# Graph network over 3125 nodes and 103125 destination-sorted edges

A Trainium2 kernel in raw Bass, and a series of changes to it. Each change is traced through the code, then its result is given.

Vector counts node degrees with PE histograms, derives each node's first edge row in `rowI`, and sets `flagI` to 1 only if the edges are sorted, no degree exceeds 64 and no block of 128 nodes starts above its row bound; `choose` then sends an engine into `rows` or `general`. In `rows`, Pool gathers `p_tab` rows by source in 51 chunks of 2048 edges into four `PG` buffers, SP stores them to `p_flat`, and `slots` loads 64 consecutive rows per node into `GB[par]`, block by block. Vector's `logits` consumes each block, while one-hot strips built through Vector, PE and Activation are stored to `strips` from `SB[0]` in `stream` and from `SB[1]`, which is `TB`. Five aggregation passes multiply strips by node tables in PSUM and collect the sums in `AGG`. Counting semaphores such as `p_got`, `p_put`, `blk_got`, `blk_used`, `idx_set`, `strip_put` and `dve_step` order the engines and DMAs.

## The inputs

The reference program's inputs, by name, type and shape:

~~~text
x: float32 [3125, 128]
src: int32 [103125]
dst: int32 [103125]
edge_type_200: int32 [103125]
edge_weight: float32 [103125]
L0_gnn_W_self: float32 [128, 128]
L0_gnn_b_self: float32 [128]
L0_gnn_W_nb: float32 [128, 128]
L0_gnn_b_nb: float32 [128]
L0_gnn_gamma: float32 [128]
L0_gnn_beta: float32 [128]
L1_gnn_mlp_w1: float32 [256, 64]
L1_gnn_mlp_b1: float32 [64]
L1_gnn_mlp_w2: float32 [64, 1]
L1_gnn_mlp_b2: float32 [1]
L1_gnn_conv_w: float32 [128, 128]
L1_gnn_conv_b: float32 [128]
L2_gnn_rel_emb: float32 [200, 128]
L2_gnn_W_lin: float32 [128, 128]
L2_gnn_W_attn: float32 [1, 128]
~~~

## The kernel

This version passes the check below. Parts that the changes do not touch are left out, as marked.

~~~python
from contextlib import ExitStack
import concourse.bass as bass
from concourse import mybir
F32 = mybir.dt.float32
BF16 = mybir.dt.bfloat16
I32 = mybir.dt.int32
ALU = mybir.AluOpType
ACT = mybir.ActivationFunctionType
AX = mybir.AxisListType
P = 128
N = 3125
F = 128
HID = 64
NREL = 200
E = 103125
B = (N + P - 1) // P
SLOT = 64
NG = -(-B // 4)
PB = (B + 1) // 2
BE = 2 * PB
CW = 16
CPB = P // CW
NCH = PB * CPB
HP, HT = 125, 825
HTP = 832
GT = 16
GC = -(-(E + SLOT) // (P * GT))
EP = GC * P * GT
ST = EP // P
AW = F + 4
AR = B * P + P
B2 = 2 * B
VN = B + 2
LN_EPS = 1e-5
EPS = 1e-9
BIG = 1e30
def build(nc, x, src, dst, etype, eweight, w_self, b_self, w_nb, b_nb, gamma, beta,
          w1, b1, w2, b2, conv_w, conv_b, rel, w_lin_t, w_attn, out):
    ctx = ExitStack()
    with ctx:
        def sb(name, shape, dt=F32):
            return ctx.enter_context(nc.sbuf_tensor(name, shape, dt))
        def sem(name):
            return ctx.enter_context(nc.semaphore(name))
        X = sb("X", [P, B, F])
        Hn = sb("Hn", [P, B, F])
        TB = sb("TB", [P, B, F])
        AGG = sb("AGG", [P, BE, F])
        STR = sb("STR", [P, 2, 2, B, P])
# ... lines 50 to 52 left out
        STC = stream[:, 0:B2 * P].bitcast(BF16).rearrange("p (a x d) -> p a x d", a=2, x=B2)
        TB3 = stream[:, B2 * P:B2 * P + 3 * B * F // 2].bitcast(BF16).rearrange("p (b w f) -> p b w f", w=3, f=F)
        inT = stream[:, 2 * B * F:2 * B * F + 4 * 4 * P].rearrange("p (a n) -> p a n", a=4)
        GB = [stream[:, i * SLOT * HID:(i + 1) * SLOT * HID] for i in range(2)]
        SB = [t.bitcast(BF16).rearrange("p (x d) -> p x d", d=P) for t in
              (stream[:, 2 * SLOT * HID:2 * SLOT * HID + B2 * P // 2], TB[:].rearrange("p b f -> p (b f)"))]
        aggf = AGG[:].rearrange("p b f -> p (b f)")
        QB = aggf[:, 0:B * HID].rearrange("p (b f) -> p b f", f=HID)
        BC = [stream[:, i * 1024:(i + 1) * 1024].bitcast(BF16) for i in range(4)]
# ... lines 62 to 73 left out
        LO = [sb(f"LO{i}", [P, P, CW], BF16) for i in range(4)]
        HM = [sb(f"HM{i}", [P, B2, CW], BF16) for i in range(2)]
        HW = [sb(f"HW{i}", [P, 3, B2, CW], BF16) for i in range(2)]
        HH = [HW[i // 2][:, i % 2, 0:B, :] for i in range(4)]
        VP = sb("VP", [P, VN, CW])
        free = 2 * SLOT * HID + B2 * P // 2
        PG = [t.rearrange("p (t f) -> p t f", f=HID) for t in
              (LO[2][:].rearrange("p a b -> p (a b)").bitcast(F32), LO[3][:].rearrange("p a b -> p (a b)").bitcast(F32),
               stream[:, free:free + GT * HID], aggf[:, B * HID:B * HID + GT * HID])]
        LS = [LO[i][:].rearrange("p a b -> p (a b)") for i in range(4)]
# ... lines 84 to 123 left out
        c2 = sb("c2", [P, BE])
        c3 = sb("c3", [P, BE])
        c4 = sb("c4", [P, BE])
        flagI = sb("flagI", [1, 1], I32)
        bad = sb("bad", [P, 4])
        dinv = sb("dinv", [P, B])
        dis = sb("dis", [P, B])
        stab = sb("stab", [P, 3, B], BF16)
        rtab = sb("rtab", [P, 3, 2], BF16)
        rcol = sb("rcol", [P, 2])
        idxA = sb("idxA", [P, GC, GT], I32)
        idxS = [sb(f"idxS{i}", [P, GT], I32) for i in range(4)]
        idxB = [sb(f"idxB{i}", [P, 1], I32) for i in range(2)]
        ZW = EP * HID // P // GT
        zrow = stream[:, 2 * B * F:2 * B * F + ZW]
        zero_l = sb("zero_l", [1, P], BF16)[:]
        zero_r = sb("zero_r", [1, B], BF16)[:]
        bank = [ctx.enter_context(nc.psum_tensor(f"bank{i}", [P, 512], F32)) for i in range(8)]
        gsrc, gdst, gtyp = (t[:].bitcast(I32)[:, 0:ST] for t in (loT, hiT, thT))
        gdstF, gwF, gew = (t.bitcast(F32)[:, 0:ST] for t in (wT[0], wT[2], mT[:]))
        gadj = wT[1].bitcast(I32)[:, 0:ST]
        LOf = [LO[i][:].rearrange("p a b -> p (a b)").bitcast(F32) for i in range(4)]
        gA, gB, gM, gMx = (LOf[0][:, i * P:(i + 1) * P] for i in range(4))
        gG, gO = LOf[1][:, 0:AW], LOf[1][:, AW:2 * AW]
        gPQ = LOf[1][:, 2 * AW:2 * AW + 2 * HID]
        gLow = LOf[2][:, 0:P]
        gc = LOf[2][:, P:P + 16]
        gi = LOf[2][:, P + 16:P + 20].bitcast(I32)
        zeros = stream[:, 0:AR * AW // P]
        p_tab = nc.dram_tensor("p_tab", (B * P, HID), F32).ap()
        p_flat = nc.dram_tensor("p_flat", (EP, HID), F32).ap()
        lo_dram = nc.dram_tensor("lo_dram", (PB, P, P), BF16).ap()
        tl_dram = nc.dram_tensor("tl_dram", (PB, P, P), BF16).ap()
        q_tab = nc.dram_tensor("q_tab", (B * P, HID), F32).ap()
        tab = nc.dram_tensor("tab", (B * P, F), F32).ap()
        acc = nc.dram_tensor("acc", (AR, AW), F32).ap()
        seg = nc.dram_tensor("seg", (AR, 1), F32).ap()
        s_tab = nc.dram_tensor("s_tab", (B * P, 1), F32).ap()
        r_tab = nc.dram_tensor("r_tab", (2 * P, 1), F32).ap()
        strips = nc.dram_tensor("strips", (PB, P, B2 * P), BF16).ap()
        x_loaded = sem("x_loaded")
        dst_loaded = sem("dst_loaded")
        w_loaded = sem("w_loaded")
        idx_loaded = sem("idx_loaded")
        const_made = sem("const_made")
        dve_step = sem("dve_step")
        zeros_made = sem("zeros_made")
        flat_zeroed = sem("flat_zeroed")
        hist_full = sem("hist_full")
        hist_used = sem("hist_used")
        hist_done = sem("hist_done")
        deg_ready = sem("deg_ready")
        prefix_done = sem("prefix_done")
        row_ready = sem("row_ready")
        src_rows = sem("src_rows")
        ew_rows = sem("ew_rows")
        typ_rows = sem("typ_rows")
        tin_ready = sem("tin_ready")
        tout_ready = sem("tout_ready")
        tout_used = sem("tout_used")
# ... lines 184 to 235 left out
        CHUNKS_BEFORE = [0, 2 * NCH, 3 * NCH, None, None]
        def choose(eng, rows, general):
            eng.wait_ge(flag_ready, 1)
            flag = eng.value_load(flagI[0:1, 0:1])
            with eng.If(flag == 1):
                rows()
            with eng.Else():
                general()
        @block.sync
        def _(sp):
            sp.dma_start(dstS[0:HP, 0:HT], dst[0:E, :].rearrange("(p t) o -> p (t o)", p=HP)).then_inc(dst_loaded, 16)
            sp.dma_start(dnext[0:HP, :], dst[1:E + 1, :].rearrange("(p t) o -> p (t o)", p=HP)).then_inc(dst_loaded, 16)
            sp.dma_start(X[:], x_v).then_inc(x_loaded, 16)
            for t, a in ((wself_s[:], w_self), (wnb_s[:], w_nb), (w1_s[:, 0:HID], w1[0:F, :]),
                         (w1_s[:, HID:2 * HID], w1[F:2 * F, :]), (conv_s[:], conv_w), (wlin_s[:], w_lin_t),
                         (bias0[:, 0, :], b_self.broadcast_to([P, F])), (bias0[:, 1, :], b_nb.broadcast_to([P, F])),
                         (bias1[:, HID:2 * HID], b1.broadcast_to([P, HID])), (biasc[:], conv_b.broadcast_to([P, F])),
                         (gam_s[:], gamma.broadcast_to([P, F])), (bet_s[:], beta.broadcast_to([P, F])),
                         (wat_s[:], w_attn.broadcast_to([P, F])), (w2_s[:], w2.broadcast_to([P, HID])),
                         (b2_s[:], b2.broadcast_to([P, 1])), (rel_s[:, 0, :], rel[0:P, :]),
                         (rel_s[0:NREL - P, 1, :], rel[P:NREL, :])):
                sp.dma_start(t, a).then_inc(w_loaded, 16)
            sp.wait_ge(zeros_made, 3)
            sp.dma_start(p_flat.rearrange("(p k n) f -> p k (n f)", p=P, k=GT),
                         zrow[:, None, :].broadcast_to([P, GT, ZW])).then_inc(flat_zeroed, 16)
            sp.dma_start(idxA[:], src[0:EP, 0:1].rearrange("(c p t) o -> p c (t o)", p=P, t=GT)).then_inc(idx_loaded, 16)
            def rows():
                sp.wait_ge(lo_ready, 1)
                sp.dma_start(lo_dram.rearrange("k d e -> d k e"), bfE.rearrange("p (k q) s -> p k (q s)", q=2)).then_inc(lo_stored, 16)
                sp.wait_ge(lo_ready, 2)
                sp.dma_start(tl_dram.rearrange("k d e -> d k e"), bfT.rearrange("p (k q) s -> p k (q s)", q=2)).then_inc(lo_stored, 16)
                sp.wait_ge(p_ready, 1)
                sp.dma_start(p_tab.rearrange("(b p) f -> p b f", p=P), T1[:, :, 0:HID]).then_inc(p_stored, 16)
                flat = p_flat.rearrange("(c p t) f -> c p (t f)", p=P, t=GT)
                def put(c, u, k):
                    sp.wait_ge(p_got[u], k)
                    sp.dma_start(flat[bass.ds(c, 1), :, :].rearrange("c p f -> p (c f)"),
                                 PG[u].rearrange("p t f -> p (t f)")).then_inc(p_put[u], 16)
                sp.wait_ge(flat_zeroed, 16)
                with sp.Fori(0, GC // 4) as i:
                    for u in range(4):
                        put(i * 4 + u, u, i * (16 * GT) + 16 * GT)
                for c in range(GC // 4 * 4, GC):
                    put(c, c % 4, 16 * GT * (c // 4 + 1))
                sp.wait_ge(s_ready, 1)
                lod = lo_dram.rearrange("k (c d) e -> (k c) (d e)", d=CW)
                tld = tl_dram.rearrange("k (c d) e -> (k c) (d e)", d=CW)
                def broadcast(c, u):
                    sp.dma_start(BC[2 * u], lod[bass.ds(c, 1), :].broadcast_to([P, CW * P])).then_inc(bc_got[2 * u], 16)
                    sp.dma_start(BC[2 * u + 1], tld[bass.ds(c, 1), :].broadcast_to([P, CW * P])).then_inc(bc_got[2 * u + 1], 16)
                for u in range(2):
                    broadcast(u, u)
                with sp.Fori(1, NCH // 2) as i:
                    for u in range(2):
                        sp.wait_ge(bc_hot, i * 2 + (u - 1))
                        broadcast(i * 2 + u, u)
                def fetch(g, k, par, first):
                    if not first:
                        sp.wait_ge(spmm_done, k + (g * PB - 1))
                    sp.dma_start(STC[:, par].rearrange("p x d -> p (x d)"),
                                 strips[bass.ds(k, 1)].rearrange("k p n -> p (k n)")).then_inc(strip_got[par], 16)
                sp.wait_ge(strip_put[0], 16 * (PB - PB // 2))
                sp.wait_ge(strip_put[1], 16 * (PB // 2))
                for g in (3, 4):
                    if g == 3:
                        sp.wait_ge(pass_in, g + 1)
                    else:
                        sp.wait_ge(spmm_done, g * PB)
                    fetch(g, 0, 0, True)
                    fetch(g, 1, 1, True)
                    with sp.Fori(1, PB // 2) as m:
                        fetch(g, m * 2, 0, False)
                        fetch(g, m * 2 + 1, 1, False)
                    fetch(g, PB - 1, 0, False)
            def general():
# ... lines 311 to 314 left out
                def sums(g):
                    sp.wait_ge(g_pass_in, g + 1)
                    sp.dma_start(tab.rearrange("(b p) f -> p b f", p=P), TB[:]).then_inc(g_tab_set, 16)
                    sp.dma_start(acc.rearrange("(p k) f -> p (k f)", p=P), zeros).then_inc(g_tab_set, 16)
                    sp.wait_ge(tile_sems[f"pass{g}"]["added"], 16 * ST)
# ... lines 320 to 329 left out
                with nc.allow_non_contiguous_dma(reason="columns of the look-ups"):
                    sp.dma_start(s_tab.rearrange("(b p) o -> p (b o)", p=P), c3[:, 0:B]).then_inc(g_col_set, 16)
                    sp.dma_start(r_tab.rearrange("(b p) o -> p (b o)", p=P), rcol[:]).then_inc(g_col_set, 16)
                sums(3)
# ... lines 334 to 340 left out
        def _(pool):
# ... lines 342 to 354 left out
            def rows():
                pool.wait_ge(row_ready, 1)
                for arr, dstt, s in ((src, srcE, src_rows), (eweight, ewE, ew_rows), (etype, typE, typ_rows)):
                    for b in range(B):
                        pool.indirect_dma_start(out=dstt[:, b, :], out_offset=None, in_=arr,
                                                in_offset=bass.IndirectOffsetOnAxis(ap=rowI[:, b:b + 1], axis=0)).then_inc(s, 16)
                pool.wait_ge(idx_loaded, 16)
                pool.wait_ge(p_stored, 16)
                def gather(c, u, k, put):
                    if put is not None:
                        pool.wait_ge(p_put[u], put)
                    pool.tensor_copy(idxS[u][:], idxA[:, bass.ds(c, 1), :].rearrange("p c t -> p (c t)")).then_inc(idx_set, 1)
                    pool.wait_ge(idx_set, k)
                    pool.nop(nofuse=True)
                    for t in range(GT):
                        pool.indirect_dma_start(out=PG[u][:, t, :], out_offset=None, in_=p_tab,
                                                in_offset=bass.IndirectOffsetOnAxis(ap=idxS[u][:, t:t + 1], axis=0)).then_inc(p_got[u], 16)
                def slots(b, par, k, used, puts):
                    if used is not None:
                        pool.wait_ge(blk_used, used)
                    pool.tensor_copy(idxB[par][:], rowI[:, bass.ds(b, 1)]).then_inc(idx_set, 1)
                    pool.wait_ge(idx_set, k)
                    for u, n in puts:
                        pool.wait_ge(p_put[u], n)
                    pool.nop(nofuse=True)
                    pool.indirect_dma_start(out=GB[par], out_offset=None, in_=p_flat,
                                            in_offset=bass.IndirectOffsetOnAxis(ap=idxB[par][:], axis=0)).then_inc(blk_got[par], 16)
                def four(m, first, last=False):
                    k = m * 6 + 4
                    gather(m * 4 + 4, 0, k + 1, m * 16 + 16)
                    gather(m * 4 + 5, 1, k + 2, m * 16 + 16)
                    slots(m * 2, 0, k + 3, None if first else m * 2 - 1,
                          [(u, m * 16 + 16) for u in range(4)])
                    gather(m * 4 + 6, 2, k + 4, m * 16 + 16)
                    if not last:
                        gather(m * 4 + 7, 3, k + 5, m * 16 + 16)
                    slots(m * 2 + 1, 1, k + (5 if last else 6), None if first else m * 2,
                          [(u, m * 16 + 32) for u in (0, 1)])
                for u in range(4):
                    gather(u, u, u + 1, None)
                pool.wait_ge(q_saved, 1)
                m4 = GC // 4 - 1
                four(0, True)
                with pool.Fori(1, m4) as m:
                    four(m, False)
                four(m4, False, True)
                slots(B - 1, 0, 6 * m4 + 10, B - 2, [(u, 16 * (m4 + 2)) for u in range(3)])
            def general():
                def gate():
                    pool.nop(nofuse=True)
                def gather(o, t, i, s):
                    pool.indirect_dma_start(out=o, out_offset=None, in_=t,
                                            in_offset=bass.IndirectOffsetOnAxis(ap=gi[:, i:i + 1], axis=0)).then_inc(s, 16)
                pool.affine_select(out=gLow, in_=ones[:], compare_op=ALU.is_gt, fill=0.0,
                                   base=0, pattern=[[-1, P]], channel_multiplier=1).then_inc(g_low, 1)
                s = tile_sems["first"]
                pool.wait_ge(g_seg_set, 16)
                with pool.Fori(0, ST) as t:
                    pool.wait_ge(s["staged"], t + 1)
                    gate()
                    gather(gc[:, 0:1], seg, 0, s["got"])
                    pool.wait_ge(s["ready"], t + 1)
                    gate()
# ... lines 418 to 454 left out
        def _(act):
# ... lines 456 to 473 left out
            def mlp_and_strips():
                def half(k, par, q, stored, gelu=True):
                    if q == 0 and stored is not None:
                        act.wait_ge(strip_put[par], stored)
                    for c in range(4 * q, 4 * q + 4):
                        save_chunk(k, c, SB[par], NCH)
# ... lines 480 to 482 left out
                    if q == 1:
                        act.wait_ge(chunk_saved, k * CPB + (NCH + CPB))
                        act.dma_start(strips[bass.ds(k, 1)].rearrange("k p n -> p (k n)"),
                                      SB[par].rearrange("p x d -> p (x d)")).then_inc(strip_put[par], 16)
                for par in range(2):
                    half(par, par, 0, None)
# ... lines 489 to 495 left out
            def one_pass(g):
                c0, k0 = CHUNKS_BEFORE[g], g * PB
                def chunks(k, par, first):
                    for c in range(CPB):
                        if c == 0 and not first:
                            act.wait_ge(spmm_done, k + (k0 - 1))
                        save_chunk(k, c, STR[:, par].rearrange("p q h d -> p (q h) d"), c0)
                def agg(k, par):
                    act.wait_ge(spmm_done, k + (k0 + 1))
                    act.copy(AGG[:, bass.ds(k * 2, 2), :], bank[4 + par][:, 0:2 * F].rearrange("p (q f) -> p q f", q=2)).then_inc(agg_saved, 1)
                if g >= 3:
                    with act.Fori(0, PB // 2) as m:
                        agg(m * 2, 0)
                        agg(m * 2 + 1, 1)
                    agg(PB - 1, 0)
                    return
                chunks(0, 0, True)
                chunks(1, 1, True)
                agg(0, 0)
                chunks(2, 0, False)
                agg(1, 1)
                with act.Fori(1, (PB - 1) // 2) as m:
                    chunks(m * 2 + 1, 1, False)
                    agg(m * 2, 0)
                    chunks(m * 2 + 2, 0, False)
                    agg(m * 2 + 1, 1)
                agg(PB - 1, 0)
            column(c2[:, 0:B], c1[:, 0:B], ACT.Sqrt)
            def rows():
                column(wE, wE, ACT.Exp)
                one_pass(0)
                column(c2[:, 0:B], c1[:, 0:B], ACT.Sqrt)
                transposed(2)
                column(c2[:, 0:B], c1[:, 0:B], ACT.Sqrt)
                column(c2[:, 0:B], c1[:, 0:B], ACT.Sqrt)
                column(c2[:, 0:B], c1[:, 0:B], ACT.Sqrt)
                transposed(1)
                mlp_and_strips()
                column(wE[:, 0:B, :], wE[:, 0:B, :], ACT.Sigmoid, bias=b2_s[:, 0:1])
                column(c2[:, 0:B], c1[:, 0:B], ACT.Sqrt)
                one_pass(1)
                transposed(1)
                column(c2[:, 0:B], c1[:, 0:B], ACT.Sqrt)
                column(rT[:], rT[:], ACT.Sigmoid)
                one_pass(2)
                transposed(1)
                column(c2[:, 0:B], c1[:, 0:B], ACT.Sqrt)
                column(c2[:, 0:B], c1[:, 0:B], ACT.Sqrt)
                one_pass(3)
                one_pass(4)
# ... lines 546 to 567 left out
            def afresh():
                cols[0], turned[0] = start
                general()
            choose(act, rows, afresh)
        @block.tensor
        def _(pe):
            pe.wait_ge(const_made, 6)
            pe.wait_ge(zeros_made, 2)
            pe.matmul(bank[0][:, 0:B], zero_l, zero_r, start=True, stop=False, skip_group_check=True)
            with pe.Fori(0, HTP // CW // 4) as i:
                for u in range(4):
# ... lines 579 to 582 left out
                    m.then_inc(hist_used, 1)
            pe.matmul(bank[0][:, 0:B], zero_l, zero_r, start=False, stop=True, skip_group_check=True).then_inc(hist_done, 1)
            pe.wait_ge(deg_ready, 1)
            pe.matmul(bank[1][:, 0:B], upper[:], deg[:, 0:B], start=True, stop=True)
            pe.matmul(bank[1][:, 32:32 + B], ones[:], deg[:, 0:B], start=True, stop=True).then_inc(prefix_done, 1)
            pe.wait_ge(bad_ready, 1)
            pe.matmul(bank[2][:, 0:1], ones[:], bad[:, 0:1], start=True, stop=True).then_inc(bad_summed, 1)
            turns = [0]
            def turn(t):
# ... lines 592 to 600 left out
            def linear(pairs):
# ... lines 602 to 627 left out
                lins[2] += NG
            def build_chunk(k, c, c0, parts, first):
                pe.wait_ge(hot_full, k * CPB + (c0 + c + 1))
                if not first:
# ... lines 632 to 638 left out
            def one_pass(g):
                c0, k0, parts = CHUNKS_BEFORE[g], g * PB, 3
                pe.wait_ge(pass_in, g + 1)
                def step(par, q, h):
                    o = bank[4 + par][:, q * F:(q + 1) * F]
                    if g < 3:
                        return pe.matmul(o, STR[:, par, q, h, :], TB[:, h, :], start=(h == 0), stop=(h == B - 1))
                    for w in range(3):
                        m = pe.matmul(o, STC[:, par, q * B + h, :], TB3[:, h, w, :],
                                      start=(h == 0 and w == 0), stop=(h == B - 1 and w == 2))
                    return m
                def product(k, par, first, some=range(B2)):
                    if some[0] == 0:
                        pe.wait_ge(chunk_saved, k * CPB + (c0 + CPB))
                        if not first:
                            pe.wait_ge(agg_saved, k + (k0 - 1))
                    for x in some:
                        m = step(par, x // B, x % B)
                    if some[-1] == B2 - 1:
                        m.then_inc(spmm_done, 1)
                def pair(k, par, first, before, first_sums):
                    for c in range(CPB):
                        build_chunk(k, c, c0, parts, first and c < 2)
                        if before:
                            product(k - 1, 1 - par, first_sums, range(B2 * c // CPB, B2 * (c + 1) // CPB))
                if g >= 3:
                    def hop(k, par, got, first):
                        pe.wait_ge(strip_got[par], got)
                        if not first:
                            pe.wait_ge(agg_saved, k + (k0 - 1))
                        for x in range(B2):
                            m = step(par, x // B, x % B)
                        m.then_inc(spmm_done, 1)
                    g0, g1 = (0, 0) if g == 3 else (16 * (PB - PB // 2), 16 * (PB // 2))
                    hop(0, 0, g0 + 16, True)
                    hop(1, 1, g1 + 16, True)
                    with pe.Fori(1, PB // 2) as m:
                        hop(m * 2, 0, m * 16 + (g0 + 16), False)
                        hop(m * 2 + 1, 1, m * 16 + (g1 + 16), False)
                    hop(PB - 1, 0, g0 + 16 * (PB - PB // 2), False)
                    return
                pair(0, 0, g == 0, False, False)
                pair(1, 1, False, True, True)
                pair(2, 0, False, True, True)
                with pe.Fori(1, (PB - 1) // 2) as m:
                    pair(m * 2 + 1, 1, False, True, False)
                    pair(m * 2 + 2, 0, False, True, False)
                product(PB - 1, 0, False)
            def rows():
                turn(tmpE)
                turn(tmpE)
                turn(maskE)
                turn(wE)
                one_pass(0)
                linear([(Hn, wself_s[:]), (AGG, wnb_s[:])])
                turn(tmpE)
                linear([(Hn, w1_s[:])])
                with pe.Fori(0, PB) as k:
                    for c in range(CPB):
                        build_chunk(k, c, NCH, 1, False)
                turn(wE)
                one_pass(1)
                linear([(AGG, conv_s[:])])
                pe.wait_ge(s_ready, 1)
                def look_up(c, u, first):
                    pe.wait_ge(bc_hot, c + 1)
                    if not first:
                        pe.wait_ge(look_used, c - 1)
                    for i in range(CW):
                        for t, tab, w, n in ((LS[2 * u], stab, 0, B), (LS[2 * u + 1], rtab, B, 2)):
                            for k in range(3):
                                m = pe.matmul(bank[u][:, i * VN + w:i * VN + w + n], t[:, i * P:(i + 1) * P], tab[:, k, :],
                                              start=(k == 0), stop=(k == 2))
                    m.then_inc(look_done, 1)
                for u in range(2):
                    look_up(u, u, True)
                with pe.Fori(1, NCH // 2) as i:
                    for u in range(2):
                        look_up(i * 2 + u, u, False)
                one_pass(2)
                linear([(AGG, wlin_s[:])])
                one_pass(3)
                one_pass(4)
            def general():
                s = tile_sems["first"]
                with pe.Fori(0, ST) as t:
                    pe.wait_ge(s["staged"], t + 1)
                    pe.matmul(bank[0][:, 0:P], gA, ident[:], start=True, stop=True)
                    pe.matmul(bank[1][:, 0:P], gB, ident[:], start=True, stop=True).then_inc(s["row"], 1)
                def add_rows(g):
                    s = tile_sems[f"pass{g}"]
                    with pe.Fori(0, ST) as t:
                        pe.wait_ge(s["staged"], t + 1)
                        pe.matmul(bank[0][:, 0:P], gA, ident[:], start=True, stop=True).then_inc(s["row"], 1)
                        pe.wait_ge(s["scaled"], t + 1)
                        pe.matmul(bank[1][:, 0:AW], gM, gG, start=True, stop=True).then_inc(s["summed"], 1)
                add_rows(0)
                linear([(Hn, wself_s[:]), (AGG, wnb_s[:])])
                linear([(Hn, w1_s[:])])
                add_rows(1)
                add_rows(2)
                linear([(AGG, conv_s[:])])
                add_rows(3)
                linear([(AGG, wlin_s[:])])
                add_rows(4)
                add_rows(5)
# ... lines 745 to 749 left out
        def _(v):
            n = [0, 0]
            def link(ins):
                n[0] += 1
                ins.then_inc(dve_step, 1)
                v.wait_ge(dve_step, n[1] + n[0])
            def tt(o, a, b, op):
                link(v.tensor_tensor(o, a, b, op))
            def ts(o, a, s1, s2, op0, op1=ALU.bypass):
                link(v.tensor_scalar(o, a, s1, s2, op0, op1) if s2 is not None else v.tensor_scalar(o, a, s1, None, op0))
            def red(o, a, op):
                link(v.tensor_reduce(o, a, AX.X, op))
            def bcb(c):
                return c[:, :, None].broadcast_to([P, B, F])
            def row(r):
                return r[:, None, :].broadcast_to([P, B, F])
# ... lines 766 to 769 left out
            def rstd(scale, add):
                n[0] += 1
                v.tensor_scalar(c1[:, 0:B], c1[:, 0:B], scale, add, ALU.mult, ALU.add).then_inc(dve_step, 1)
                v.wait_ge(dve_step, n[1] + n[0])
                v.nop().then_inc(col_ready, 1)
                ask_column()
                link(v.reciprocal(c2[:, 0:B], c2[:, 0:B]))
# ... lines 777 to 780 left out
            def centred(o, i):
                red(c3[:, 0:B], i, ALU.add)
                ts(c3[:, 0:B], c3[:, 0:B], 1.0 / F, None, ALU.mult)
                tt(o, i, bcb(c3[:, 0:B]), ALU.subtract)
                tt(T2, o, o, ALU.mult)
                red(c1[:, 0:B], T2, ALU.add)
            def norm_in():
                centred(Hn[:], X[:])
                rstd(1.0 / F, LN_EPS)
                link(v.scalar_tensor_tensor(out=Hn[:], in0=Hn[:], scalar=0.0, in1=bcb(c2[:, 0:B]),
                                            op0=ALU.max, op1=ALU.mult))
            v.memset(zero_l, 0.0).then_inc(zeros_made, 1)
            v.memset(zero_r, 0.0).then_inc(zeros_made, 1)
            v.memset(zrow, 0.0).then_inc(zeros_made, 1)
            link(v.memset(dlo, -1.0))
            link(v.memset(dhi, -1.0))
            v.wait_ge(const_made, 3)
            link(v.tensor_copy(iotaLo[:].rearrange("p a b -> p (a b)"), T1[:, 8:24, :].rearrange("p b f -> p (b f)").bitcast(I32)))
            link(v.tensor_copy(slotI[:], slotI[:].bitcast(I32)))
            link(v.tensor_copy(iotaP[:], iotaP[:].bitcast(I32)))
            ts(halfB[:], iotaP[:], float(SLOT), float(B), ALU.is_ge, ALU.mult)
            link(v.tensor_copy(iotaHi[:], iotaLo[:, 0:VN, :]))
            ts(iotaHi[:, 0:B, :], iotaLo[:, 0:B, :], halfB[:, 0:1], None, ALU.add)
            v.wait_ge(dst_loaded, 32)
            link(v.memset(bad[:], 0.0))
            tt(ddiff[0:HP, :], dnext[0:HP, :], dstS[0:HP, 0:HT], ALU.subtract)
            red(bad[0:HP, 1:2], ddiff[0:HP, :], ALU.min)
            ts(bad[0:HP, 0:1], bad[0:HP, 1:2], 0.0, None, ALU.is_lt)
            ts(dloI[0:HP, 0:HT], dstS[0:HP, 0:HT], P - 1, None, ALU.bitwise_and)
            ts(dstS[0:HP, 0:HT], dstS[0:HP, 0:HT], 7, None, ALU.logical_shift_right)
            link(v.tensor_copy(dlo[0:HP, 0:HT], dloI[0:HP, 0:HT]))
            link(v.tensor_copy(dhi[0:HP, 0:HT], dstS[0:HP, 0:HT]))
            def hist(c, u, wait):
                if wait is not None:
                    v.wait_ge(hist_used, wait)
                v.tensor_tensor(LO[u][0:HP], dlo[0:HP, None, bass.ds(c * CW, CW)].broadcast_to([HP, P, CW]),
# ... lines 817 to 819 left out
            for u in range(4):
                hist(u, u, None)
            with v.Fori(1, HTP // CW // 4) as i:
                for u in range(4):
                    hist(i * 4 + u, u, i * 4 + (u - 3))
            v.wait_ge(hist_done, 1)
            link(v.memset(deg[:], 0.0))
            v.tensor_copy(deg[:, 0:B], bank[0][:, 0:B]).then_inc(deg_ready, 1)
            v.wait_ge(deg_ready, 1)
            v.wait_ge(prefix_done, 1)
            link(v.tensor_copy(tot[:], bank[1][:, 32:32 + B]))
            link(v.tensor_tensor_scan(scn[:], tot[:], tot[:], 0.0, ALU.add, ALU.bypass))
            tt(scn[:], scn[:], tot[:], ALU.subtract)
            tt(rowf[:], scn[:], bank[1][:, 0:B], ALU.add)
            v.tensor_copy(rowI[:], rowf[:]).then_inc(row_ready, 1)
            red(bad[:, 2:3], deg[:, 0:B], ALU.max)
            ts(bad[:, 2:3], bad[:, 2:3], float(SLOT), None, ALU.is_gt)
            ts(c3[:, 0:B], slotI[:, 0:B], 2.0 * P * GT, float(2 * P * GT - SLOT), ALU.mult, ALU.add)
            tt(c3[:, 0:B], scn[:], c3[:, 0:B], ALU.is_gt)
            red(bad[:, 3:4], c3[:, 0:B], ALU.max)
            tt(bad[:, 2:3], bad[:, 2:3], bad[:, 3:4], ALU.add)
            n[0] += 1
            v.tensor_tensor(bad[:, 0:1], bad[:, 0:1], bad[:, 2:3], ALU.add).then_inc(dve_step, 1)
            v.wait_ge(dve_step, n[0])
            v.nop().then_inc(bad_ready, 1)
            v.wait_ge(bad_summed, 1)
            v.tensor_scalar(flagI[0:1, 0:1], bank[2][0:1, 0:1], 0.0, None, ALU.is_equal).then_inc(flag_ready, 1)
            tt(maskE[:], slotI[:, None, :].broadcast_to([P, BE, SLOT]), deg[:, :, None].broadcast_to([P, BE, SLOT]), ALU.is_lt)
            v.wait_ge(x_loaded, 16)
            norm_in()
            link(v.tensor_copy(TB[:], Hn[:]))
            turns = [0]
            def turned(fn):
                turns[0] += 1
                v.wait_ge(tout_ready, turns[0])
                for b4 in range(4):
                    w = min(512, PB * P - b4 * 512)
                    fn(slice(b4 * 512, b4 * 512 + w), bank[b4][:, 0:w])
                v.nop().then_inc(tout_used, 1)
            def turn_in():
                v.nop().then_inc(tin_ready, 1)
            def split3(cols, a):
# ... lines 862 to 865 left out
                link(v.tensor_copy(wT[2][:, cols], rT[:, cols]))
            def chunk(k, c, c0, first, weights, parts):
                at = bass.ds(k * P + c * CW, CW)
                u = c % 2
# ... lines 870 to 876 left out
                v.tensor_tensor(HW[u][:, 0:parts], HM[u][:, None, :, :].broadcast_to([P, parts, B2, CW]),
                                weights[:, :, None, at].broadcast_to([P, parts, B2, CW]), ALU.mult).then_inc(hot_full, 1)
            def one_pass(g):
                v.nop().then_inc(pass_in, 1)
                if g < 3:
                    c0 = CHUNKS_BEFORE[g]
                    for c in range(CPB):
                        chunk(0, c, c0, g == 0 and c < 2, W3[:], 3)
                    with v.Fori(1, PB) as k:
                        n[1] = k * CPB - CPB
                        for c in range(CPB):
                            chunk(k, c, c0, False, W3[:], 3)
                    n[1] = 0
                    n[0] += NCH - 2 * CPB
                v.wait_ge(agg_saved, (g + 1) * PB)
            outs = [0]
            def linear(o, bias):
                v.nop().then_inc(lin_in, 1)
                for g in range(NG):
                    k, m = outs[0], min(4, B - 4 * g)
                    v.wait_ge(lin_ready, k + 1)
                    got = bank[2 + k % 2][:, 0:m * P].rearrange("p (b f) -> p b f", f=F)
                    if bias is None:
                        i = v.tensor_copy(o[:, 4 * g:4 * g + m, :], got)
                    else:
                        i = v.tensor_tensor(o[:, 4 * g:4 * g + m, :], got, bias[:, None, :].broadcast_to([P, m, F]), ALU.add)
                    i.then_inc(lin_taken, 1)
                    outs[0] += 1
                v.wait_ge(lin_taken, outs[0])
            A = AGG[:, 0:B, :]
            def l0_output():
# ... lines 908 to 914 left out
                tt(A, A, bcb(c2[:, 0:B]), ALU.mult)
                v.wait_ge(w_loaded, 16 * 17)
                tt(bias0[:, 0, :], bias0[:, 0, :], bias0[:, 1, :], ALU.add)
                linear(T1, bias0[:, 0, :])
# ... lines 919 to 934 left out
                link(v.memset(bias1[:, 0:HID], 0.0))
                linear(T1, bias1[:])
                v.nop().then_inc(p_ready, 1)
            def l1_output():
                tt(A, A, TB[:], ALU.add)
                tt(A, A, bcb(dinv[:]), ALU.mult)
                linear(T1, biasc[:])
                tt(X[:], X[:], T1, ALU.add)
            def l2_columns():
                norm_in()
                tt(T1, Hn[:], row(wat_s[:]), ALU.mult)
                red(c3[:, 0:B], T1, ALU.add)
                tt(T2[:, 0, :], rel_s[:, 0, :], wat_s[:], ALU.mult)
                red(rcol[:, 0:1], T2[:, 0, :], ALU.add)
                link(v.memset(rcol[:, 1:2], 0.0))
                tt(T2[0:NREL - P, 1, :], rel_s[0:NREL - P, 1, :], wat_s[0:NREL - P, :], ALU.mult)
                red(rcol[0:NREL - P, 1:2], T2[0:NREL - P, 1, :], ALU.add)
            def l2_output():
                linear(T1, None)
                link(v.scalar_tensor_tensor(out=X[:], in0=T1, scalar=0.0, in1=X[:], op0=ALU.max, op1=ALU.add))
            def l3_input():
                norm_in()
                ts(c1[:, 0:B], deg[:, 0:B], 1.0, None, ALU.max)
                v.nop().then_inc(col_ready, 1)
                ask_column()
                link(v.reciprocal(c2[:, 0:B], c2[:, 0:B]))
                ts(c3[:, 0:B], deg[:, 0:B], 1.0, None, ALU.min)
                tt(dis[:], c2[:, 0:B], c3[:, 0:B], ALU.mult)
                tt(TB[:], Hn[:], bcb(dis[:]), ALU.mult)
            def split_table():
                for w in range(3):
                    link(v.tensor_copy(TB3[:, :, w, :], TB[:]))
                    if w < 2:
                        tt(TB[:], TB[:], TB3[:, :, w, :], ALU.subtract)
            def l3_middle():
                tt(A, A, bcb(dis[:]), ALU.mult)
# ... lines 971 to 977 left out
            def rows():
# ... lines 979 to 1021 left out
                link(v.memset(wE, 0.0))
                def slots(par):
                    return GB[par].rearrange("p (s f) -> p s f", f=HID)
                def half(k, q, got, first):
                    for c in range(4 * q, 4 * q + 4):
                        chunk(k, c, NCH, False, mT[:, None, :], 1)
# ... lines 1028 to 1033 left out
                def logits(b, par):
                    v.wait_ge(blk_gelu, b + 1)
                    link(v.tensor_tensor(slots(par), slots(par), w2_s[:, None, :].broadcast_to([P, SLOT, HID]), ALU.mult))
                    link(v.tensor_reduce(wE[:, bass.ds(b, 1), :].rearrange("p b s -> p (b s)"), slots(par), AX.X, ALU.add))
                    v.nop().then_inc(blk_used, 1)
                half(0, 0, 16, True)
                half(0, 1, 16, False)
                n0 = n[0]
                with v.Fori(1, PB - 1) as k:
                    n[1] = (k - 1) * (CPB + 4)
                    half(k, 0, k * 16 + 16, False)
# ... lines 1045 to 1047 left out
                n[0] = n0 + (PB - 2) * (CPB + 4)
                half(PB - 1, 0, 16 * PB, False)
                for c in range(4, CPB):
                    chunk(PB - 1, c, NCH, False, mT[:, None, :], 1)
                logits(B - 1, 0)
                v.nop().then_inc(col_ready, 1)
                ask_column()
                tt(wE, wE, maskE[:], ALU.mult)
                turn_in()
                red(c1[:], wE, ALU.add)
                rstd(1.0, 1.0)
                link(v.tensor_copy(dinv[:], c2[:, 0:B]))
                v.wait_ge(strip_put[0], 16 * (PB - PB // 2))
                v.wait_ge(strip_put[1], 16 * (PB // 2))
                tt(TB[:], Hn[:], bcb(dinv[:]), ALU.mult)
                turned(split3)
                one_pass(1)
                l1_output()
                l2_columns()
                for tab, col in ((stab, c3[:, 0:B]), (rtab, rcol[:])):
                    for k in range(3):
                        link(v.tensor_copy(tab[:, k, :], col))
                        if k < 2:
                            tt(col, col, tab[:, k, :], ALU.subtract)
                v.nop().then_inc(s_ready, 1)
                def hot(c, u, k, first):
                    for j in range(2):
                        v.wait_ge(bc_got[2 * u + j], k * 16)
                    if not first:
                        v.wait_ge(look_done, c - 1)
                    v.tensor_scalar(LS[2 * u], BC[2 * u], iotaP[:, 0:1], None, ALU.is_equal)
# ... lines 1079 to 1118 left out
            def general():
# ... lines 1120 to 1127 left out
                def at(a, t):
                    return a[:, bass.ds(t, 1)]
# ... lines 1130 to 1134 left out
                ts(gc[:, 5:6], iotaP[:], float(B * P), None, ALU.add)
                def first(t):
                    s = tile_sems["first"]
                    link(v.tensor_copy(gc[:, 2:3], at(gdstF, t)))
                    link(v.tensor_copy(gc[:, 3:4], at(gew, t)))
                    link(v.tensor_copy(gi[:, 0:1], at(gdst, t)))
                    link(v.tensor_copy(gA, gc[:, 2:3].broadcast_to([P, P])))
                    v.tensor_copy(gB, gc[:, 3:4].broadcast_to([P, P])).then_inc(s["staged"], 1)
                    v.wait_ge(s["row"], t + 1)
                    ts(gM, bank[0][:, 0:P], gc[:, 2:3], None, ALU.is_equal)
# ... lines 1145 to 1168 left out
                def add_rows(g):
# ... lines 1170 to 1173 left out
                    def tile(t):
# ... lines 1175 to 1177 left out
                        link(v.tensor_copy(gi[:, 1:2], at(gadj, t)))
                        v.tensor_copy(gA, gc[:, 2:3].broadcast_to([P, P])).then_inc(s["staged"], 1)
                        v.wait_ge(s["row"], t + 1)
                        ts(gM, bank[0][:, 0:P], gc[:, 2:3], None, ALU.is_equal)
# ... lines 1182 to 1238 left out
_INS = [("x", "x"), ("src", "src"), ("dst", "dst"), ("etype", "edge_type_200"), ("eweight", "edge_weight"),
# ... lines 1240 to 1243 left out
def kernel(**inputs):
# ... lines 1245 to 1256 left out
    args = [nc.dram_tensor(k, v.shape, mybir.dt.from_np(v.dtype), kind="ExternalInput").ap() for k, v in a.items()]
    out = nc.dram_tensor("out_dram", (B * P, F), F32, kind="ExternalOutput").ap()
# ... lines 1259 to 1262 left out
~~~

## The check

Each version is built for the chip and then run in the instruction-level simulator with its race detector on. The run must end, and the outputs must be finite and agree with the reference within bounds. A version can fail by a data race (a PSUM bank conflict among them), a semaphore race, a deadlock, NaN or inf, wrong values, a read of memory that it has not written, or a refusal by the build. The simulator fills memory that was never written with NaN and refuses most reads of bytes that still belong to an earlier tile.

## Change 1, to the kernel above

~~~diff
--- before.py
+++ after.py
@@ -370,8 +370,6 @@
                         pool.indirect_dma_start(out=PG[u][:, t, :], out_offset=None, in_=p_tab,
                                                 in_offset=bass.IndirectOffsetOnAxis(ap=idxS[u][:, t:t + 1], axis=0)).then_inc(p_got[u], 16)
                 def slots(b, par, k, used, puts):
-                    if used is not None:
-                        pool.wait_ge(blk_used, used)
                     pool.tensor_copy(idxB[par][:], rowI[:, bass.ds(b, 1)]).then_inc(idx_set, 1)
                     pool.wait_ge(idx_set, k)
                     for u, n in puts:
~~~

The change removes the wait on blk_used from slots, leaving the waits on idx_set and p_put before the indirect load into GB[par]. Two things are to be checked: whether each load into GB[par] starts only after logits has finished with the block held there, and whether idxB[par] is rewritten only after the earlier indirect load has read it.

`logits(b, par)` multiplies and reduces the block in `GB[par]` and then raises `blk_used` by one. `slots(b, ...)` used to wait for `b - 1`, which means blocks 0 to b-2 were finished. What remains is `idx_set`, raised by Pool's own copies, and `p_put`, raised by SP's stores out of `PG`. Neither follows from `logits`, so the load of block 2 can overwrite block 0 in `GB[0]`.

`slots(0, 0, ...)` fills `idxB[0]` and issues the load that raises `blk_got[0]` to 16. Pool then runs `gather` for chunks 6 and 7, `slots(1, 1, ...)`, chunks 8 and 9, and reaches `slots(2, 0, ...)`, whose first instruction copies into `idxB[0]`. Besides `idx_set`, the waits passed on the way are `p_put[2]` and `p_put[3]` at 16 and `p_put[0]` and `p_put[1]` at 32. The last two concern chunks 4 and 5, gathered before that load.

The Trainium skill, "DMA: Bandwidth & Descriptors", says only the full completion count shows that a DMA has ended. The copy rewrites indices which the load may still be reading. It precedes the block load inside `slots`, so this race is met before the one on `GB[0]`.

Verdict: it fails with a data race.

Result: the version failed with a data race.

~~~text
RaceCondition: Single-core race (core 0)
WRITE(idxB0) without proper synchronization with prior op READ(idxB0) that updates blk_got0 to 16, but this WRITE only waited on blk_got0 >= 0.
Prior Instruction I-847 :  PL DMACopy out=[dt.float32@STR_set:[[12800, 128], [1, 4096]]] in=[dt.float32@p_flat_set:[[64, 104448], [1, 64]], dt.int32@idxB0_set:[[1, 128], [1, 1]], R[Pool_last_index_845]] queue=qPoolDynamic mode=Copy oob_is_err=True cce_op=AluOpType.bypass single_packet=False ant_dge_precooked=False  update:S[blk_got0]+=16
Current Instruction I-1097 :  PL TensorCopy out=[dt.int32@idxB0_set:[[1, 128], [1, 1]]] in=[dt.int32@rowI_set:R[Pool_tmp_1102][[25, 128], [1, 1]]]  update:S[idx_set]++1
~~~

## Change 2, to the kernel above

~~~diff
--- before.py
+++ after.py
@@ -134,8 +134,6 @@
         idxA = sb("idxA", [P, GC, GT], I32)
         idxS = [sb(f"idxS{i}", [P, GT], I32) for i in range(4)]
         idxB = [sb(f"idxB{i}", [P, 1], I32) for i in range(2)]
-        ZW = EP * HID // P // GT
-        zrow = stream[:, 2 * B * F:2 * B * F + ZW]
         zero_l = sb("zero_l", [1, P], BF16)[:]
         zero_r = sb("zero_r", [1, B], BF16)[:]
         bank = [ctx.enter_context(nc.psum_tensor(f"bank{i}", [P, 512], F32)) for i in range(8)]
@@ -168,7 +166,6 @@
         const_made = sem("const_made")
         dve_step = sem("dve_step")
         zeros_made = sem("zeros_made")
-        flat_zeroed = sem("flat_zeroed")
         hist_full = sem("hist_full")
         hist_used = sem("hist_used")
         hist_done = sem("hist_done")
@@ -255,9 +252,6 @@
                          (b2_s[:], b2.broadcast_to([P, 1])), (rel_s[:, 0, :], rel[0:P, :]),
                          (rel_s[0:NREL - P, 1, :], rel[P:NREL, :])):
                 sp.dma_start(t, a).then_inc(w_loaded, 16)
-            sp.wait_ge(zeros_made, 3)
-            sp.dma_start(p_flat.rearrange("(p k n) f -> p k (n f)", p=P, k=GT),
-                         zrow[:, None, :].broadcast_to([P, GT, ZW])).then_inc(flat_zeroed, 16)
             sp.dma_start(idxA[:], src[0:EP, 0:1].rearrange("(c p t) o -> p c (t o)", p=P, t=GT)).then_inc(idx_loaded, 16)
             def rows():
                 sp.wait_ge(lo_ready, 1)
@@ -271,7 +265,6 @@
                     sp.wait_ge(p_got[u], k)
                     sp.dma_start(flat[bass.ds(c, 1), :, :].rearrange("c p f -> p (c f)"),
                                  PG[u].rearrange("p t f -> p (t f)")).then_inc(p_put[u], 16)
-                sp.wait_ge(flat_zeroed, 16)
                 with sp.Fori(0, GC // 4) as i:
                     for u in range(4):
                         put(i * 4 + u, u, i * (16 * GT) + 16 * GT)
@@ -370,35 +363,32 @@
                         pool.indirect_dma_start(out=PG[u][:, t, :], out_offset=None, in_=p_tab,
                                                 in_offset=bass.IndirectOffsetOnAxis(ap=idxS[u][:, t:t + 1], axis=0)).then_inc(p_got[u], 16)
                 def slots(b, par, k, used, puts):
-                    if used is not None:
-                        pool.wait_ge(blk_used, used)
                     pool.tensor_copy(idxB[par][:], rowI[:, bass.ds(b, 1)]).then_inc(idx_set, 1)
                     pool.wait_ge(idx_set, k)
                     for u, n in puts:
                         pool.wait_ge(p_put[u], n)
+                    if used is not None:
+                        pool.wait_ge(blk_used, used)
                     pool.nop(nofuse=True)
                     pool.indirect_dma_start(out=GB[par], out_offset=None, in_=p_flat,
                                             in_offset=bass.IndirectOffsetOnAxis(ap=idxB[par][:], axis=0)).then_inc(blk_got[par], 16)
-                def four(m, first, last=False):
-                    k = m * 6 + 4
-                    gather(m * 4 + 4, 0, k + 1, m * 16 + 16)
-                    gather(m * 4 + 5, 1, k + 2, m * 16 + 16)
+                def four(m, first):
+                    k = m * 6 + 3
+                    gather(m * 4 + 3, 3, k + 1, None if first else m * 16)
+                    gather(m * 4 + 4, 0, k + 2, m * 16 + 16)
                     slots(m * 2, 0, k + 3, None if first else m * 2 - 1,
-                          [(u, m * 16 + 16) for u in range(4)])
-                    gather(m * 4 + 6, 2, k + 4, m * 16 + 16)
-                    if not last:
-                        gather(m * 4 + 7, 3, k + 5, m * 16 + 16)
-                    slots(m * 2 + 1, 1, k + (5 if last else 6), None if first else m * 2,
-                          [(u, m * 16 + 32) for u in (0, 1)])
-                for u in range(4):
+                          [(u, m * 16 + 16) for u in (0, 1, 2)])
+                    gather(m * 4 + 5, 1, k + 4, m * 16 + 16)
+                    gather(m * 4 + 6, 2, k + 5, m * 16 + 16)
+                    slots(m * 2 + 1, 1, k + 6, None if first else m * 2,
+                          [(3, m * 16 + 16), (0, m * 16 + 32)])
+                for u in range(3):
                     gather(u, u, u + 1, None)
                 pool.wait_ge(q_saved, 1)
-                m4 = GC // 4 - 1
                 four(0, True)
-                with pool.Fori(1, m4) as m:
+                with pool.Fori(1, GC // 4) as m:
                     four(m, False)
-                four(m4, False, True)
-                slots(B - 1, 0, 6 * m4 + 10, B - 2, [(u, 16 * (m4 + 2)) for u in range(3)])
+                slots(B - 1, 0, 6 * (GC // 4) + 4, B - 2, [(u, 16 * (GC // 4 + 1)) for u in range(3)] + [(3, 16 * (GC // 4))])
             def general():
                 def gate():
                     pool.nop(nofuse=True)
@@ -791,7 +781,6 @@
                                             op0=ALU.max, op1=ALU.mult))
             v.memset(zero_l, 0.0).then_inc(zeros_made, 1)
             v.memset(zero_r, 0.0).then_inc(zeros_made, 1)
-            v.memset(zrow, 0.0).then_inc(zeros_made, 1)
             link(v.memset(dlo, -1.0))
             link(v.memset(dhi, -1.0))
             v.wait_ge(const_made, 3)
@@ -834,7 +823,7 @@
             v.tensor_copy(rowI[:], rowf[:]).then_inc(row_ready, 1)
             red(bad[:, 2:3], deg[:, 0:B], ALU.max)
             ts(bad[:, 2:3], bad[:, 2:3], float(SLOT), None, ALU.is_gt)
-            ts(c3[:, 0:B], slotI[:, 0:B], 2.0 * P * GT, float(2 * P * GT - SLOT), ALU.mult, ALU.add)
+            ts(c3[:, 0:B], slotI[:, 0:B], 2.0 * P * GT, float(P * GT - SLOT), ALU.mult, ALU.add)
             tt(c3[:, 0:B], scn[:], c3[:, 0:B], ALU.is_gt)
             red(bad[:, 3:4], c3[:, 0:B], ALU.max)
             tt(bad[:, 2:3], bad[:, 2:3], bad[:, 3:4], ALU.add)
@@ -1057,8 +1046,6 @@
                 red(c1[:], wE, ALU.add)
                 rstd(1.0, 1.0)
                 link(v.tensor_copy(dinv[:], c2[:, 0:B]))
-                v.wait_ge(strip_put[0], 16 * (PB - PB // 2))
-                v.wait_ge(strip_put[1], 16 * (PB // 2))
                 tt(TB[:], Hn[:], bcb(dinv[:]), ALU.mult)
                 turned(split3)
                 one_pass(1)
~~~

The change drops the zero fill of p_flat and two strip_put waits, reorders the gathers in four, moves the blk_used wait below the idxB copy, and tightens the row bound. Two things are to be checked: whether the p_put waits cover every p_flat row that slots reads under the new bound, and whether idxB[par] is rewritten only after the earlier indirect load has read it.

For block 2m, `slots` waits for chunks 4m, 4m+1 and 4m+2, and `gather(m * 4 + 3, 3, ...)` has waited for chunk 4m-1: rows below 8192m + 6144 are stored. In `rows` the flag guarantees `scn[b]` <= 4096b + 1984, so 64 rows from the start of block 2m+1 end at 8192m + 6144. Block 2m+1 adds chunks 4m+3 and 4m+4, up to 8192m + 10240, again the bound's value. Block 24 waits for 208 and 192, all 51 chunks. No zero fill is needed.

Inside `rows`, the copy into `idxB[0]` for block 2 precedes its wait on `blk_used`, and no earlier Pool wait follows from block 0's load. Whether that copy is issued depends on `flagI`.

`E / N` is 33, hence 4224 edges per block and a start of 101376 for block 24, where the bound is 100288. Staying within it would take at least 2837 edges on the last 53 nodes, over 53 each. At the mean degree `is_gt` gives 1, `flagI` is 0 and `choose` takes `general`. Neither `slots` nor the now unguarded `TB` rewrite of `rows` is issued there. No edited line stands in `general`, and PE's `zeros_made` wait for 2 is met by `zero_l` and `zero_r`.

Verdict: it passes the check.

Result: the version passed the check.

## Change 3, to the kernel above

~~~diff
--- before.py
+++ after.py
@@ -134,8 +134,6 @@
         idxA = sb("idxA", [P, GC, GT], I32)
         idxS = [sb(f"idxS{i}", [P, GT], I32) for i in range(4)]
         idxB = [sb(f"idxB{i}", [P, 1], I32) for i in range(2)]
-        ZW = EP * HID // P // GT
-        zrow = stream[:, 2 * B * F:2 * B * F + ZW]
         zero_l = sb("zero_l", [1, P], BF16)[:]
         zero_r = sb("zero_r", [1, B], BF16)[:]
         bank = [ctx.enter_context(nc.psum_tensor(f"bank{i}", [P, 512], F32)) for i in range(8)]
@@ -168,7 +166,6 @@
         const_made = sem("const_made")
         dve_step = sem("dve_step")
         zeros_made = sem("zeros_made")
-        flat_zeroed = sem("flat_zeroed")
         hist_full = sem("hist_full")
         hist_used = sem("hist_used")
         hist_done = sem("hist_done")
@@ -255,9 +252,6 @@
                          (b2_s[:], b2.broadcast_to([P, 1])), (rel_s[:, 0, :], rel[0:P, :]),
                          (rel_s[0:NREL - P, 1, :], rel[P:NREL, :])):
                 sp.dma_start(t, a).then_inc(w_loaded, 16)
-            sp.wait_ge(zeros_made, 3)
-            sp.dma_start(p_flat.rearrange("(p k n) f -> p k (n f)", p=P, k=GT),
-                         zrow[:, None, :].broadcast_to([P, GT, ZW])).then_inc(flat_zeroed, 16)
             sp.dma_start(idxA[:], src[0:EP, 0:1].rearrange("(c p t) o -> p c (t o)", p=P, t=GT)).then_inc(idx_loaded, 16)
             def rows():
                 sp.wait_ge(lo_ready, 1)
@@ -271,7 +265,6 @@
                     sp.wait_ge(p_got[u], k)
                     sp.dma_start(flat[bass.ds(c, 1), :, :].rearrange("c p f -> p (c f)"),
                                  PG[u].rearrange("p t f -> p (t f)")).then_inc(p_put[u], 16)
-                sp.wait_ge(flat_zeroed, 16)
                 with sp.Fori(0, GC // 4) as i:
                     for u in range(4):
                         put(i * 4 + u, u, i * (16 * GT) + 16 * GT)
@@ -791,7 +784,6 @@
                                             op0=ALU.max, op1=ALU.mult))
             v.memset(zero_l, 0.0).then_inc(zeros_made, 1)
             v.memset(zero_r, 0.0).then_inc(zeros_made, 1)
-            v.memset(zrow, 0.0).then_inc(zeros_made, 1)
             link(v.memset(dlo, -1.0))
             link(v.memset(dhi, -1.0))
             v.wait_ge(const_made, 3)
@@ -834,7 +826,7 @@
             v.tensor_copy(rowI[:], rowf[:]).then_inc(row_ready, 1)
             red(bad[:, 2:3], deg[:, 0:B], ALU.max)
             ts(bad[:, 2:3], bad[:, 2:3], float(SLOT), None, ALU.is_gt)
-            ts(c3[:, 0:B], slotI[:, 0:B], 2.0 * P * GT, float(2 * P * GT - SLOT), ALU.mult, ALU.add)
+            ts(c3[:, 0:B], slotI[:, 0:B], 2.0 * P * GT, float(P * GT - SLOT), ALU.mult, ALU.add)
             tt(c3[:, 0:B], scn[:], c3[:, 0:B], ALU.is_gt)
             red(bad[:, 3:4], c3[:, 0:B], ALU.max)
             tt(bad[:, 2:3], bad[:, 2:3], bad[:, 3:4], ALU.add)
@@ -1057,8 +1049,6 @@
                 red(c1[:], wE, ALU.add)
                 rstd(1.0, 1.0)
                 link(v.tensor_copy(dinv[:], c2[:, 0:B]))
-                v.wait_ge(strip_put[0], 16 * (PB - PB // 2))
-                v.wait_ge(strip_put[1], 16 * (PB // 2))
                 tt(TB[:], Hn[:], bcb(dinv[:]), ALU.mult)
                 turned(split3)
                 one_pass(1)
~~~

The change removes the zero fill of p_flat with zrow and flat_zeroed, tightens the row bound behind the flag, and drops two strip_put waits before TB is written. Two things are to be checked: whether the strips stores out of SB[1] have ended before TB is rewritten, and whether every p_flat row that slots reads has been stored by put.

Activation stores the strips with `strip_put[par]`, seven from `SB[0]` and six from `SB[1]`, which is `TB`. Those stores sit in `mlp_and_strips`, called from Activation's `rows`; the rewrite `tt(TB[:], Hn[:], bcb(dinv[:]), ALU.mult)` sits in Vector's `rows`. With the two waits gone, no printed Vector wait covers the sixth store, so the place rests on whether `rows` runs.

The flag needs `scn[b]` <= 4096b + 1984 for every block. `E / N` is 33, which is 4224 edges per block of 128 nodes. At the mean, block 24 starts at row 101376 and the bound there is 100288; only 2837 or more edges on the last 53 nodes, over 53 each, would keep it within. `is_gt` yields 1, the sum in `bank[2]` is not 0, `flagI` becomes 0 and `choose` takes `general`. Neither the strip stores nor this rewrite is issued.

`slots` and `put` are defined in `rows` as well, so no `p_flat` row is read at all and the missing zero fill has no reader. `general` works through `tab`, `acc` and `seg`, and none of its lines is edited. PE's `zeros_made` wait for 2 is still met by `zero_l` and `zero_r`.

Verdict: it passes the check.

Result: the version passed the check.

## Change 4, to the kernel above

~~~diff
--- before.py
+++ after.py
@@ -255,9 +255,6 @@
                          (b2_s[:], b2.broadcast_to([P, 1])), (rel_s[:, 0, :], rel[0:P, :]),
                          (rel_s[0:NREL - P, 1, :], rel[P:NREL, :])):
                 sp.dma_start(t, a).then_inc(w_loaded, 16)
-            sp.wait_ge(zeros_made, 3)
-            sp.dma_start(p_flat.rearrange("(p k n) f -> p k (n f)", p=P, k=GT),
-                         zrow[:, None, :].broadcast_to([P, GT, ZW])).then_inc(flat_zeroed, 16)
             sp.dma_start(idxA[:], src[0:EP, 0:1].rearrange("(c p t) o -> p c (t o)", p=P, t=GT)).then_inc(idx_loaded, 16)
             def rows():
                 sp.wait_ge(lo_ready, 1)
@@ -271,7 +268,6 @@
                     sp.wait_ge(p_got[u], k)
                     sp.dma_start(flat[bass.ds(c, 1), :, :].rearrange("c p f -> p (c f)"),
                                  PG[u].rearrange("p t f -> p (t f)")).then_inc(p_put[u], 16)
-                sp.wait_ge(flat_zeroed, 16)
                 with sp.Fori(0, GC // 4) as i:
                     for u in range(4):
                         put(i * 4 + u, u, i * (16 * GT) + 16 * GT)
~~~

The change removes the store of zrow into p_flat and the wait on flat_zeroed, keeping the memset of zrow and its increment of zeros_made. Two things are to be checked: whether every p_flat row that slots reads has been stored by put, and whether later writers and readers of the part of stream under zrow are ordered after that memset.

SP's `put` runs for chunks 0 to 50, 2048 rows each, which is all 104448 rows of `p_flat`. For block 2m, `slots` waits until `p_put[0]` to `p_put[3]` reach 16m + 16: chunks up to 4m+3, rows below 8192m + 8192. `rows` runs only if `scn[b]` <= 4096b + 4032, so 64 rows from the start of block 2m+1 end at 8192m + 8192. For block 2m+1, chunks 4m+4 and 4m+5 extend this to 8192m + 12288, the bound's value again. Block 24 waits for 208 on three semaphores, and chunk 47 was awaited by block 22, so every row read has been stored.

`zrow` is columns 6400 to 9664 of `stream`, under `GB[1]`, `SB[0]`, `TB3`, `inT` and half of `STR`. Its memset is Vector's third instruction, and the Trainium skill, "PSUM — Partial Sum Buffer", states that Vector's queue is strict FIFO. Vector's own later writes follow the `dve_step` wait of the next `link`. Activation enters `rows` after `flag_ready`, and Pool's `rows` opens with `row_ready`; Vector raises both later. SP's `STC` and `BC` end at or before column 6400. PE's `zeros_made` wait for 2 does not need the third.

Verdict: it passes the check.

Result: the version passed the check.

## Change 5, on top of change 3

~~~diff
--- before.py
+++ after.py
@@ -166,6 +166,7 @@
         const_made = sem("const_made")
         dve_step = sem("dve_step")
         zeros_made = sem("zeros_made")
+        flat_zeroed = sem("flat_zeroed")
         hist_full = sem("hist_full")
         hist_used = sem("hist_used")
         hist_done = sem("hist_done")
@@ -363,12 +364,12 @@
                         pool.indirect_dma_start(out=PG[u][:, t, :], out_offset=None, in_=p_tab,
                                                 in_offset=bass.IndirectOffsetOnAxis(ap=idxS[u][:, t:t + 1], axis=0)).then_inc(p_got[u], 16)
                 def slots(b, par, k, used, puts):
-                    if used is not None:
-                        pool.wait_ge(blk_used, used)
                     pool.tensor_copy(idxB[par][:], rowI[:, bass.ds(b, 1)]).then_inc(idx_set, 1)
                     pool.wait_ge(idx_set, k)
                     for u, n in puts:
                         pool.wait_ge(p_put[u], n)
+                    if used is not None:
+                        pool.wait_ge(blk_used, used)
                     pool.nop(nofuse=True)
                     pool.indirect_dma_start(out=GB[par], out_offset=None, in_=p_flat,
                                             in_offset=bass.IndirectOffsetOnAxis(ap=idxB[par][:], axis=0)).then_inc(blk_got[par], 16)
@@ -826,7 +827,7 @@
             v.tensor_copy(rowI[:], rowf[:]).then_inc(row_ready, 1)
             red(bad[:, 2:3], deg[:, 0:B], ALU.max)
             ts(bad[:, 2:3], bad[:, 2:3], float(SLOT), None, ALU.is_gt)
-            ts(c3[:, 0:B], slotI[:, 0:B], 2.0 * P * GT, float(P * GT - SLOT), ALU.mult, ALU.add)
+            ts(c3[:, 0:B], slotI[:, 0:B], 2.0 * P * GT, float(2 * P * GT - SLOT), ALU.mult, ALU.add)
             tt(c3[:, 0:B], scn[:], c3[:, 0:B], ALU.is_gt)
             red(bad[:, 3:4], c3[:, 0:B], ALU.max)
             tt(bad[:, 2:3], bad[:, 2:3], bad[:, 3:4], ALU.add)
~~~

The change restores the looser row bound, declares flat_zeroed again, and moves the blk_used wait in slots from before the idxB copy to just before the indirect load. Two things are to be checked: whether the p_put waits cover every p_flat row that slots reads under that bound, and whether idxB[par] is rewritten only after the earlier indirect load has read it.

For block 2m, `slots` waits until all four `p_put` reach 16m + 16, so rows below 8192m + 8192 are stored. The bound is 4096b + 4032; the last node of the block starts no later than `scn[2m+1]`, and its 64 rows end at 8192m + 8192. For block 2m+1 both sides are 8192m + 12288. The rows are covered. At 33 edges per node block 24 starts at 101376, under 102336, so `flagI` is 1 and `rows` runs.

`slots(0, 0, ...)` issues a load that reads `idxB[0]` and raises `blk_got[0]` to 16. `slots(2, 0, ...)` now opens with the copy into `idxB[0]`; its wait for `blk_used` at 1 comes after. Between the two, Pool waits only on `idx_set` and on `p_put` for chunks 2 to 5, all gathered before that load. Neither `slots(0, ...)` nor `slots(1, ...)` has a `blk_used` wait, since `used` is `None`.

So the copy can replace the indices while block 0's load still reads them. The unguarded `TB` rewrite comes only after all 25 `logits`.

Verdict: it fails with a data race.

Result: the version failed with a data race.

~~~text
RaceCondition: Single-core race (core 0)
WRITE(idxB0) without proper synchronization with prior op READ(idxB0) that updates blk_got0 to 16, but this WRITE only waited on blk_got0 >= 0.
Prior Instruction I-844 :  PL DMACopy out=[dt.float32@STR_set:[[12800, 128], [1, 4096]]] in=[dt.float32@p_flat_set:[[64, 104448], [1, 64]], dt.int32@idxB0_set:[[1, 128], [1, 1]], R[Pool_last_index_842]] queue=qPoolDynamic mode=Copy oob_is_err=True cce_op=AluOpType.bypass single_packet=False ant_dge_precooked=False  update:S[blk_got0]+=16
Current Instruction I-1094 :  PL TensorCopy out=[dt.int32@idxB0_set:[[1, 128], [1, 1]]] in=[dt.int32@rowI_set:R[Pool_tmp_1099][[25, 128], [1, 1]]]  update:S[idx_set]++1
~~~

## Change 6, on top of change 3

~~~diff
--- before.py
+++ after.py
@@ -369,6 +369,8 @@
                     pool.wait_ge(idx_set, k)
                     for u, n in puts:
                         pool.wait_ge(p_put[u], n)
+                    if used is not None:
+                        pool.wait_ge(blk_used, used)
                     pool.nop(nofuse=True)
                     pool.indirect_dma_start(out=GB[par], out_offset=None, in_=p_flat,
                                             in_offset=bass.IndirectOffsetOnAxis(ap=idxB[par][:], axis=0)).then_inc(blk_got[par], 16)
@@ -826,7 +828,7 @@
             v.tensor_copy(rowI[:], rowf[:]).then_inc(row_ready, 1)
             red(bad[:, 2:3], deg[:, 0:B], ALU.max)
             ts(bad[:, 2:3], bad[:, 2:3], float(SLOT), None, ALU.is_gt)
-            ts(c3[:, 0:B], slotI[:, 0:B], 2.0 * P * GT, float(P * GT - SLOT), ALU.mult, ALU.add)
+            ts(c3[:, 0:B], slotI[:, 0:B], 2.0 * P * GT, float(2 * P * GT - SLOT), ALU.mult, ALU.add)
             tt(c3[:, 0:B], scn[:], c3[:, 0:B], ALU.is_gt)
             red(bad[:, 3:4], c3[:, 0:B], ALU.max)
             tt(bad[:, 2:3], bad[:, 2:3], bad[:, 3:4], ALU.add)
~~~

The change adds a second blk_used wait in slots, after the p_put waits, and restores the looser row bound behind the flag. Two things are to be checked: whether the added wait on blk_used can always be met at its place in the order of four, and whether the p_put waits cover every p_flat row that slots reads under that bound.

`slots` already opens with `pool.wait_ge(blk_used, used)`, and the added line repeats the same value. Nothing printed lowers `blk_used`, so the second wait passes at once and blocks nothing.

The bound is now 4096b + 4032. Block 2m waits for chunks up to 4m+3, rows below 8192m + 8192, exactly where 64 rows from the start of block 2m+1 end; block 2m+1 reaches 8192m + 12288 on both sides. The rows are covered. At 33 edges per node block 24 starts at 101376, under 102336, so `flagI` is 1 and `rows` runs.

What decides is `TB`. `SB[1]` is `TB` in bfloat16, and Activation stores it to `strips` for the six odd values of `k`, raising `strip_put[1]` to 96. Before refilling `SB[1]` for `k` = 11, Activation can wait for no more than the five earlier stores, 80; in the printed lines the sixth is awaited only by SP, ahead of passes 3 and 4. The version it starts from has no printed Vector wait on `strip_put`. Vector's `tt(TB[:], Hn[:], bcb(dinv[:]), ALU.mult)` follows Activation's work, but the Trainium skill, "DMA: Bandwidth & Descriptors", makes the completion count the proof that a DMA has ended, and an issued store gives none. The rewrite races with the sixth store's read.

Verdict: it fails with a data race.

Result: the version failed with a data race.

~~~text
RaceCondition: Single-core race (core 0)
WRITE(TB) without proper synchronization with prior op READ(TB) that updates strip_put1 to 96, but this WRITE only waited on strip_put1 >= 80. The prior op is SDMA packets on HWDGE queue of Activation (qActDynamicHW) engines 0,1,2,3,4,5,6,7,8,9,10,11,12,13,14,15 (#11 on engine 0).
Prior Instruction I-2133 : ACT DMACopy out=[dt.bfloat16@strips_set:R[Activation_tmp_2131][[6400, 128], [1, 6400]], R64[Activation_bcreg1_lo:Activation_bcreg1_hi]] in=[dt.bfloat16@TB_set:[[6400, 128], [1, 6400]], R64[Activation_bcreg1_lo:Activation_bcreg1_hi]] queue=qActDynamicHW mode=Copy oob_is_err=True cce_op=AluOpType.bypass single_packet=False ant_dge_precooked=True  update:S[strip_put1]+=16
[cut]
~~~
